# A change to a kernel

A Trainium2 kernel in raw Bass. Each change is traced through the code before it is run; then its result is given, and at the end why.

## The inputs

From the reference program:

~~~python
kernel_name = 'mk_hybrid_d1_jaxref_r8_0df43d'
~~~

The reference program's inputs, by name, type and shape:

~~~text
L0_attn_a_hidden_states: float32 [2, 2048, 128]
L0_attn_a_router_w: float32 [128, 4]
L0_attn_a_router_b: float32 [4]
L0_attn_a_ln_g: float32 [4, 128]
L0_attn_a_ln_b: float32 [4, 128]
L0_attn_a_m_win: float32 [128, 512]
L0_attn_a_m_conv: float32 [4, 256]
L0_attn_a_m_alog: float32 [256]
L0_attn_a_m_wbc: float32 [256, 128]
L0_attn_a_m_wdt: float32 [256]
L0_attn_a_m_dtb: float32 [256]
L0_attn_a_m_dskip: float32 [256]
L0_attn_a_m_wout: float32 [256, 128]
L0_attn_a_tc_theta: float32 []
L0_attn_a_tc_w: float32 [128, 128]
L0_attn_a_tc_b: float32 [128]
L0_attn_a_w_q: float32 [128, 128]
L0_attn_a_w_k: float32 [128, 128]
L0_attn_a_w_v: float32 [128, 128]
L0_attn_a_w_o: float32 [128, 128]
L0_attn_a_wlam_conv: float32 [4, 128]
L0_attn_a_moe_wg: float32 [128, 8]
L0_attn_a_moe_w1: float32 [8, 128, 512]
L0_attn_a_moe_b1: float32 [8, 512]
L0_attn_a_moe_w2: float32 [8, 512, 128]
L0_attn_a_moe_b2: float32 [8, 128]
L0_attn_b_W_q: float32 [128, 128]
L0_attn_b_b_q: float32 [128]
L0_attn_b_W_k: float32 [128, 128]
L0_attn_b_b_k: float32 [128]
L0_attn_b_W_v: float32 [128, 128]
L0_attn_b_b_v: float32 [128]
L0_attn_b_W_o: float32 [128, 128]
L0_attn_b_b_o: float32 [128]
L0_ffn_Wq: float32 [128, 1024]
L0_ffn_bq: float32 [1024]
L0_ffn_Wk: float32 [128, 1024]
L0_ffn_bk: float32 [1024]
L0_ffn_Wv: float32 [128, 1024]
L0_ffn_bv: float32 [1024]
L0_ffn_Wr: float32 [128, 16]
L0_ffn_br: float32 [16]
L0_ffn_Wo: float32 [256, 128]
L0_ffn_bo: float32 [128]
~~~

## The kernel

This version passes the check below. Parts that the changes do not touch are left out, as marked.

~~~python
from contextlib import ExitStack
import numpy as np
import concourse.bass as bass
from concourse import mybir
from concourse.alu_op_type import AluOpType as ALU
F32, BF16, I32 = mybir.dt.float32, mybir.dt.bfloat16, mybir.dt.int32
ACT = mybir.ActivationFunctionType
X = mybir.AxisListType.X
P = 128
D = 128
BANK = 512
NEG_LOG = 7
# ... lines 13 to 20 left out
    def up(self, *event):
        assert self.events[self.raised] == event, (self.events[self.raised], event)
        self.raised += 1
        return self.sem, 1
# ... lines 25 to 55 left out
    before = (o < h).astype(np.float32).reshape(1, 256)
# ... lines 57 to 64 left out
def build(nc, a, out, shape, phases=("H", "M", "T", "C", "D", "E", "F", "E2")):
    NB, S, _ = shape
    NT = S // P
    R = NB * NT
    T, V, A, G, SP = nc.tensor, nc.vector, nc.scalar, nc.gpsimd, nc.sync
    ctx = ExitStack()
    with ctx:
# ... lines 72 to 76 left out
        def signal(name, events):
            events = [e if isinstance(e, tuple) else (e,) for e in events]
            base = totals.get(name, 0)
            totals[name] = base + len(events)
            return Signal(semaphore(name), base, events)
# ... lines 82 to 104 left out
        psum = ctx.enter_context(nc.psum_tensor("psum", [P, 8, BANK], F32))
        bank = lambda k: psum[:, k, :]
# ... lines 107 to 111 left out
        ident = sb(ctx, "ident", [P, P])
# ... lines 113 to 131 left out
        halves = lambda rs, of: [(*r, g) for r in rs for g in range(2 if r[0] == "Co" else 4) if g % 2 in of]
# ... lines 133 to 168 left out
        def pe_turn_group(ph, b, g, bk, src):
            for q in range(4):
                last = T.transpose(bank(bk)[:, q * P:(q + 1) * P], src[:, 4 * g + q, :], ident[:, :])
# ... lines 172 to 175 left out
        def act_channels(ph, b, g, bk, o):
            A.wait_ge(*ch_turned(ph, b, g))
            A.copy(o, bank(bk)).then_inc(*ch_act.up(ph, b, g))
# ... lines 179 to 181 left out
        SP.dma_start(ident[:, :], a["c_ident"]).then_inc(*first.one())
# ... lines 183 to 191 left out
        V.tensor_copy(identb[:, :], ident[:, :])
# ... lines 193 to 248 left out
        def phase_M():
# ... lines 250 to 255 left out
            with ExitStack() as st:
# ... lines 257 to 308 left out
                summed = signal("m_decay_sums", [(b, i, j) for b in bs for i in its for j in range(5)])
# ... lines 310 to 353 left out
                def pe_front(b, i, j):
# ... lines 355 to 365 left out
                    last.then_inc(*summed.up(b, i, j))
                def pe_turn(b, i):
                    bk = pe_misc(b, "turn", i)
                    for c in range(C2):
                        last = T.transpose(bk[:, c * P:(c + 1) * P], xz[:, i, c * P:(c + 1) * P], ident[:, :])
                    last.then_inc(*x_turned.up(b, i))
# ... lines 372 to 397 left out
                def pe_y(b, i):
                    T.wait_ge(*y_done(b, i))
                    bk = pe_misc(b, "y", i)
                    for c in range(C2):
                        last = T.transpose(bk[:, c * P:(c + 1) * P], yy[:, c * P:(c + 1) * P], ident[:, :])
# ... lines 403 to 409 left out
                def pe():
                    enter(T)
                    T.wait_ge(*ld.all())
                    for b in range(NB):
# ... lines 414 to 440 left out
                        for i in range(2):
                            pe_turn(b, i)
# ... lines 443 to 446 left out
                        for i in range(NT):
                            pe_mix(b, i)
                            for j in range(5):
                                if i + 1 < NT:
                                    pe_front(b, i + 1, j)
                                if i + 2 < NT and j == 0:
                                    pe_turn(b, i + 2)
# ... lines 454 to 545 left out
                def act_front(b, i, j):
                    s = i % 2
                    bd = 2 + (5 * i + j) % 2
                    A.wait_ge(*summed(b, i, j))
# ... lines 550 to 558 left out
                def act_turn(b, i):
# ... lines 560 to 562 left out
                    A.copy(xT[:, i % 2], misc_bank("turn", i)[:, 0:C2 * P].rearrange("p (c t) -> p c t", c=C2)).then_inc(*xT_done.up(b, i))
                def act_bc(b, i):
# ... lines 565 to 569 left out
                    A.copy(bctok[:, s, :], misc_bank("bc", i)[:, 0:2 * N])
                    A.copy(bct[:, s], misc_bank("bc", i)[0:N, P:3 * P].rearrange("p (c t) -> p c t", c=2)).then_inc(*bc_done.up(b, i))
                def act_y(b, i):
# ... lines 573 to 575 left out
                    A.copy(yT[:, :, :], misc_bank("y", i)[:, 0:C2 * P].rearrange("p (c t) -> p c t", c=C2)).then_inc(*yT_done.up(b, i))
# ... lines 577 to 650 left out
        def phase_T():
            with ExitStack() as st:
# ... lines 653 to 689 left out
                def dve():
# ... lines 691 to 693 left out
                    half = float(np.float32(np.pi))
                    for b in range(NB):
                        enter(V)
                        if b == 0:
# ... lines 698 to 702 left out
                            vstep(V.tensor_scalar(th[:, :], th[:, :], half, -half, ALU.min, ALU.max))
# ... lines 704 to 741 left out
        def phase_C():
# ... lines 743 to 748 left out
            with ExitStack() as st:
                wqkv = sb(st, "w_qkv", [P, 3 * D])
                wo = sb(st, "w_o", [P, D])
# ... lines 752 to 767 left out
                oT = aT
# ... lines 769 to 773 left out
                summed = signal("wl_sums_made", bs)
# ... lines 775 to 788 left out
                for g in range(HB):
# ... lines 790 to 798 left out
                    for kt in range(CT):
                        for hh in range(4):
                            steps.append(("exp", g, kt, hh))
# ... lines 802 to 821 left out
                quads = [(g, kt) for g in range(HB) for kt in range(CT)]
# ... lines 823 to 830 left out
                units = [(g, kt, hh) for g in range(HB) for kt in range(CT) for hh in range(4)]
                unit_at = {u: n for n, u in enumerate(units)}
                def sp():
# ... lines 834 to 836 left out
                    SP.dma_start(wo[:, :], a["w_o"]).then_inc(*ld.one())
# ... lines 838 to 873 left out
                def pe_exp(b, g, kt, hh):
                    bk = pe_slot(b, ("exp", g, kt, hh))
                    h = (4 * g + hh) % 8
                    for j in range(2):
                        last = T.matmul(bank(bk + j), kT[:, h, kt * P:(kt + 1) * P], qT[:, h, j * BANK:(j + 1) * BANK], start=True, stop=True)
                    last.then_inc(*second_pass.up(b, g, kt, hh))
                def pe_av(b, g, kt, j):
                    if j == 0:
                        T.wait_ge(*exped(b, g, kt, 3))
                        if kt == 0 and g:
                            T.wait_ge(*oc_done(b, g - 1))
                    for hh in range(4):
                        at = unit_at[g, kt, hh] % 8
                        last = T.matmul(bank(6 + j)[32 * hh:32 * hh + HD + 1, :], vp[:, kt, 4 * g + hh, :],
                                        prob[:, at, j * BANK:(j + 1) * BANK], start=(kt == 0), stop=(kt == CT - 1),
                                        skip_group_check=True, tile_position=(0, 32 * hh))
                    last.then_inc(*valued.up(b, g, kt, j))
                def pe_norm(b, g):
                    T.wait_ge(*oc_done(b, g))
                    bk = pe_slot(b, ("norm", g))
                    for q4 in range(2):
                        for q in range(4):
                            t = 4 * q4 + q
                            last = T.transpose(bank(bk + q4)[:, q * P:(q + 1) * P], oc[:, t * P:(t + 1) * P], ident[:, :])
                        last.then_inc(*o_turned.up(b, g, q4))
                def pe():
                    enter(T)
                    T.wait_ge(*ld.all())
                    for b in bs:
# ... lines 903 to 908 left out
                        T.wait_ge(*summed(b))
# ... lines 910 to 916 left out
                        for step in order:
                            kind, at = step[0], step[1:]
                            if kind == "qrow" and at[0] % 4 == 0:
                                g = at[0] // 4
                                if g:
                                    for half in range(2):
                                        pe_av(b, g - 1, CT - 1, half)
                                T.wait_ge(*max_rows(b, g))
                            if kind == "norm" and at[0] == HB - 1:
                                for half in range(2):
                                    pe_av(b, HB - 1, CT - 1, half)
                            if kind == "rows":
                                pe_rows(b, *at)
                            elif kind == "max":
                                pe_max(b, *at)
                            elif kind == "qrow":
                                pe_qrow(b, *at)
                            elif kind == "norm":
                                pe_norm(b, *at)
                            else:
                                g, kt, hh = at
                                if kt == 0 and hh == 0:
                                    T.wait_ge(*q_done(b, 4 * g + 3))
                                if kt and hh in (2, 3):
                                    pe_av(b, g, kt - 1, hh - 2)
# ... lines 942 to 948 left out
                        for j in range(2):
                            T.matmul(bank(2 + j), wo[:, :], oT[:, j * BANK:(j + 1) * BANK], start=True, stop=True).then_inc(*wo_made.up(b, j))
                        T.wait_ge(*conved(b))
                        for g in range(4):
                            for q in range(4):
                                t = 4 * g + q
                                last = T.transpose(bank(4 + g)[:, q * P:(q + 1) * P], cv[:, t * P:(t + 1) * P], ident[:, :])
# ... lines 956 to 965 left out
                def dve():
                    enter(V)
                    for b in bs:
# ... lines 969 to 982 left out
                        V.tensor_tensor(aT[:, :], eo[:, :, 0], eo[:, :, 1], ALU.add).then_inc(*summed.up(b))
                        V.tensor_tensor(dT[:, :], eo[:, :, 0], eo[:, :, 1], ALU.subtract)
                        V.wait_ge(*padded(b))
                        for g in range(CT // 4):
                            ts = slice(4 * g, 4 * g + 4)
# ... lines 988 to 1001 left out
                        for step in order:
# ... lines 1003 to 1007 left out
                            elif kind == "qrow" and at[0] % 4 == 0:
                                g = at[0] // 4
                                hs = slice(4 * g, 4 * g + 4)
# ... lines 1011 to 1023 left out
                            elif kind == "norm":
# ... lines 1025 to 1040 left out
                        dve_channels("Co", b, 0, 0, oT[:, 0:BANK])
# ... lines 1042 to 1062 left out
                def act():
                    enter(A)
                    for b in bs:
# ... lines 1066 to 1071 left out
                        for g in range(CT // 4):
                            ts = slice(4 * g, 4 * g + 4)
                            if g:
                                A.wait_ge(*spread_v(b, g - 1))
                            for q in range(4):
                                i = 4 * g + q
                                A.wait_ge(*projected(b, i))
                                A.copy(qf[:, q, :], bank(4 + i % 4)[:, 0:2 * D])
                                A.copy(vp[:, i, :, 0:HD], bank(4 + i % 4)[:, 2 * D:3 * D].rearrange("p (h x) -> p h x", x=HD)).then_inc(*copied.up(b, i))
                            for n, k, c, turn in turns:
                                if turn in (1, 4):
                                    A.wait_ge(*parted(b, g, n))
                                    last = A.copy(spread_out(k, ts, n, c), part8(n, D * k))
                            last.then_inc(*spread_a.up(b, g))
                        for step in order:
                            kind, at = step[0], step[1:]
                            if kind == "rows":
                                h = at[0]
                                for n, dst in enumerate((qT, kT)):
                                    A.wait_ge(*rows_turned(b, h, n))
                                    A.copy(dst[:, h % 8, :], psum[0:ROWS, slot(*step) + n, :].bitcast(BF16)).then_inc(*rows_done.up(b, h, n))
                            elif kind == "qrow":
                                A.wait_ge(*q_turned(b, *at))
                                A.copy(qT[:, at[0] % 8, :], psum[0:ROWS, slot(*step), :].bitcast(BF16)).then_inc(*q_done.up(b, *at))
                            elif kind == "exp":
# ... lines 1097 to 1103 left out
                        act_channels("Co", b, 1, 1, oT[:, BANK:2 * BANK])
                        leave(A)
                def pool():
# ... lines 1107 to 1111 left out
                    for b in bs:
# ... lines 1113 to 1115 left out
                        for g in range(CT // 4):
                            ts = slice(4 * g, 4 * g + 4)
# ... lines 1118 to 1130 left out
        def phase_D():
# ... lines 1132 to 1135 left out
            with ExitStack() as st:
# ... lines 1137 to 1160 left out
                NU, NGR = len(units), len(groups)
                made = signal("moe_up_made", [(n, f) for n in range(NU) for f in range(FT)])
                gelued = signal("moe_gelu_done", [(n, f) for n in range(NU) for f in range(FT)])
                scaled = signal("moe_h_gated", [(n, f) for n in range(NU) for f in range(FT)])
                down = signal("moe_down_made", range(NU))
# ... lines 1166 to 1177 left out
                for n in range(NU):
# ... lines 1179 to 1186 left out
                def pe_late(*u):
                    n = late_at[u]
                    if n >= 2:
# ... lines 1190 to 1192 left out
                        elif kind == "lg":
                            T.wait_ge(*lg_read(*at))
                        elif kind == "gt":
# ... lines 1196 to 1219 left out
                def pe_route(b):
# ... lines 1221 to 1238 left out
                    T.transpose(bank(pe_late("gt", b))[:, 0:P], gcol[:, :, :].rearrange("p e i -> p (e i)"), ident[:, :]).then_inc(*g_turned.up(b))
# ... lines 1240 to 1254 left out
                def pe_finish(k):
                    T.wait_ge(*y_copied(k))
                    bk = pe_late("fin", k)
                    for q in range(4):
                        last = T.transpose(bank(bk)[:, q * P:(q + 1) * P], yT[:, k % 2, q * P:(q + 1) * P], ident[:, :])
                    last.then_inc(*y_turned.up(k))
                def pe():
# ... lines 1262 to 1281 left out
                    pe_down(NU - 1)
# ... lines 1283 to 1345 left out
                def dve():
# ... lines 1347 to 1350 left out
                    for n in range(NU):
# ... lines 1352 to 1404 left out
                dve()
                act()
                pool()
        def phase_E(tag):
            NHE, HDE, NA = 16, 64, 4
            NPAIR = NA // 2
            SC = 1.0 / float(np.sqrt(HDE))
            NPIECE, NQK = 20, 16
            with ExitStack() as st:
                def buf(name, shp, dt=F32):
                    return sb(st, "f_" + name + "_" + tag, shp, dt)
                wr = buf("wr", [P, NHE])
                br = buf("br", [1, NHE])
                wo = buf("wo", [P, NPAIR, D])
                bo = buf("bo", [P, D])
                before = buf("before", [1, NHE * NHE])
                index = buf("index", [1, NHE])
                ws = buf("wqk", [P, NB, 2, NA, 2, HDE])
                wv = buf("wv", [P, NB, NA, HDE])
                bqk = buf("bqk", [P, NB, 2, NA])
                bv = buf("bv", [P, NB, NA, HDE])
                pooled = buf("pooled", [P, 1])
                d = buf("dist", [1, NHE])
                sc = buf("sc", [1, 2])
                rank = buf("rank", [1, NHE])
                pos = buf("pos", [1, NHE])
                idf = buf("idf", [1, NA])
                idi = buf("idi", [1, NB, NA], I32)
                qk2 = buf("qk", [P, 2, 2, 2, S])
                vt = buf("v", [P, 2, NT, 2, HDE])
                pT = buf("pT", [P, 4, NT, P])
                m2 = buf("m2", [P, 4, 2])
                nm = buf("nm", [P, 4])
                rs = buf("rs", [P, 8, 2])
                oT = buf("oT", [P, 2, P])
                pb = hid[:, :, :].rearrange("p (s i) n -> p s (i n)", s=2)
                cm, eq = (norm[0:1, 2 * n:2 * n + 2, :].rearrange("p a n -> p (a n)").rearrange("p (h o) -> p h o", o=NHE) for n in range(2))
                duos = [(b, jp) for b in range(NB) for jp in range(NPAIR)]
                NP_ = len(duos)
                units = [(n, i, h) for n in range(NP_) for i in range(NT) for h in range(2)]
                NU = len(units)
                UP = 2 * NT
                tiles = range(NU // 2)
                ld = loads("ffn_loads")
                heads = {d_: loads(f"ffn_heads_{d_[0]}_{d_[1]}") for d_ in duos}
                qk = [(n, m) for n in range(NP_) for m in range(NQK)]
                vs = [(n, m) for n in range(NP_) for m in range(NQK, NPIECE)]
                dist = signal("logits_made", range(NB))
                pool_ = signal("ffn_pooled", range(NB))
                dist_read = signal("logits_read", range(NB))
                shifted = signal("logits_shifted", range(NB))
                exped_d = signal("logits_exp", range(NB))
                chosen = signal("ffn_heads_chosen", range(NB))
                biased = signal("ffn_bias_added", range(NB))
                piece = signal("ffn_piece_made", [(n, m) for n in range(NP_) for m in range(NPIECE)])
                qk_done = signal("ffn_qk_done", qk)
                v_done = signal("ffn_v_done", vs)
                scored = signal("ffn_scored", [(u, f) for u in range(NU) for f in range(2)])
# ... lines 1463 to 1471 stand in the diff
                proj = signal("ffn_projected", [(t, h) for t in tiles for h in range(2)])
                summed = signal("ffn_out_added", [(t, h) for t in tiles for h in range(2)])
                def v_at(u):
                    n, i, h = units[u]
                    return 2 * i + h
                last_bank = []
                for u in range(NU + 3):
                    n = units[min(u, NU - 1)][0]
                    m = v_at(min(u, NU - 1))
                    pieces = u < NU and n + 1 < NP_
                    if pieces and m < NPIECE:
                        last_bank.append(("piece", n + 1, m))
                    if u >= 4 and u % 2 == 0:
                        last_bank.append(("proj", (u - 4) // 2))
                    if n == 0 and m == NPIECE + 3 and u < NU:
                        last_bank += [("ch", 1, g) for g in range(4)]
                        last_bank.append(("dist", 1))
                last_at = {u: n for n, u in enumerate(last_bank)}
                def pe_last(*user):
                    n = last_at[user]
                    if n:
                        kind, at = last_bank[n - 1][0], last_bank[n - 1][1:]
                        if kind == "piece":
                            T.wait_ge(*(qk_done if at[1] < NQK else v_done)(*at))
                        elif kind == "proj":
                            T.wait_ge(*summed(*at, 1))
                        elif kind == "dist":
                            T.wait_ge(*dist_read(*at))
                        else:
                            T.wait_ge(*(ch_act if at[1] % 2 else ch_dve)(tag, *at))
                    return 7
                def sp():
                    enter(SP)
                    SP.dma_start(wr[:, :], a["Wr"]).then_inc(*ld.one())
                    SP.dma_start(br[:, :], a["br"].rearrange("(o n) -> o n", o=1)).then_inc(*ld.one())
                    SP.dma_start(wo[:, :, :], a["Wo"].rearrange("(j p) d -> p j d", p=P)).then_inc(*ld.one())
                    SP.dma_start(bo[:, :], bcast(a["bo"], P)).then_inc(*ld.one())
                    SP.dma_start(before[:, :], a["c_before"][0:1, :]).then_inc(*ld.one())
                    SP.dma_start(index[:, :], a["c_index"][0:1, :]).then_inc(*ld.one())
                    for b in range(NB):
                        SP.wait_ge(*chosen(b))
                        for j in range(NA):
                            sel = heads[b, j // 2]
                            hsel = SP.value_load(idi[0:1, b, j:j + 1], min_val=0, max_val=NHE - 1)
                            at = bass.ds(hsel * HDE, HDE)
                            for n, name in enumerate(("Wq", "Wk")):
                                SP.dma_start(ws[:, b, n, j, :, :], wide(a[name][:, at].rearrange("p (o x) -> p o x", o=1), 1, 2)).then_inc(*sel.one())
                            with nc.allow_non_contiguous_dma("one bias per channel"):
                                for n, name in enumerate(("bq", "bk")):
                                    for r in range(2):
                                        SP.dma_start(bqk[64 * r:64 * r + 64, b, n, j:j + 1],
                                                     a[name][at].rearrange("(p o) -> p o", o=1)).then_inc(*sel.one())
                            SP.dma_start(wv[:, b, j, :], a["Wv"][:, at]).then_inc(*sel.one())
                            SP.dma_start(bv[:, b, j, :], wide(a["bv"][at].rearrange("(o n) -> o n", o=1), 0, P)).then_inc(*sel.one())
                    leave(SP)
                def pe_choose(b, banks):
                    T.wait_ge(*ln_out(tag, b))
                    for g in range(4):
                        pe_turn_group(tag, b, g, banks("ch", b, g), norm)
                    T.wait_ge(*pool_(b))
                    if b == 0:
                        T.wait_ge(*ld.all())
                    T.matmul(bank(banks("dist", b))[0:1, 0:NHE], pooled[:, :], wr[:, :], start=True, stop=True).then_inc(*dist.up(b))
                def pe_piece(n, m, bk):
                    b, jp = duos[n]
                    if m == 0:
                        T.wait_ge(*heads[b, jp].all())
                    if m < NQK:
                        g, h, kq = m // 4, m // 2 % 2, m % 2
                        T.matmul(bank(bk), ws[:, b, kq, 2 * jp + h, :, :], chans[:, b, PAD + g * BANK:PAD + (g + 1) * BANK],
                                 start=True, stop=True).then_inc(*piece.up(n, m))
                    else:
                        for q in range(4):
                            t = 4 * (m - NQK) + q
                            last = T.matmul(bank(bk)[:, q * P:(q + 1) * P], chans[:, b, PAD + t * P:PAD + (t + 1) * P],
                                            wv[:, b, 2 * jp:2 * jp + 2, :], start=True, stop=True)
                        last.then_inc(*piece.up(n, m))
                def pe_scores(u):
                    n, i, h = units[u]
                    w = n % 2
                    qs = slice(i * P, (i + 1) * P)
                    if i == 0 and h == 0:
                        T.wait_ge(*qk_done(n, NQK - 1))
                    for f in range(2):
                        if u:
                            T.wait_ge(*exped(u - 1, f))
                        for jj in range(2):
                            cs = slice((f * 2 + jj) * BANK, (f * 2 + jj + 1) * BANK)
                            half = slice(64 * jj, 64 * jj + 64)
# ... lines 1561 to 1580 stand in the diff
                            T.wait_ge(*oT_done(t - 1))
                    for kt in range(half * NT // 2, (half + 1) * NT // 2):
                        for h in range(2):
                            last = T.matmul(bank(6)[64 * h:64 * h + 64, 0:P], vt[:, n % 2, kt, h, :], pT[:, (2 * t + h) % 4, kt, :],
# ... lines 1585 to 1599 stand in the diff
                    pe_choose(0, lambda kind, b, g=4: g)
                    for m in range(NPIECE):
                        if m >= 8:
                            T.wait_ge(*qk_done(0, m - 8))
                        pe_piece(0, m, m % 8)
                    T.wait_ge(*v_done(0, NPIECE - 1))
                    T.wait_ge(*qk_done(0, NQK - 1))
                    pe_scores(0)
                    for u in range(NU + 3):
                        if u + 1 < NU:
                            pe_scores(u + 1)
                        n, m = units[min(u, NU - 1)][0], v_at(min(u, NU - 1))
                        if ("piece", n + 1, m) in last_at and u < NU:
# ... lines 1613 to 1624 stand in the diff
                            pe_choose(1, pe_last)
                    leave(T)
                def dve_choose(b, bank_of):
                    yield from dve_norm(tag, res, norm[:, :, :], b, 1e-5)
                    for g in range(4):
                        if g % 2 == 0:
                            dve_channels(tag, b, g, bank_of("ch", b, g), chan(b, g))
                        yield
                    V.wait_ge(*ch_dve(tag, b, 2))
                    V.wait_ge(*ch_act(tag, b, 3))
                    vstep(V.tensor_reduce(pooled[:, :], chans[:, b, PAD:PAD + S], X, ALU.add))
                    V.tensor_scalar(pooled[:, :], pooled[:, :], 1.0 / S, None, ALU.mult).then_inc(*pool_.up(b))
                    V.wait_ge(*dist(b))
                    if b == 0:
                        V.wait_ge(*ld.all())
                    V.tensor_tensor(d[:, :], bank(bank_of("dist", b))[0:1, 0:NHE], br[:, :], ALU.add).then_inc(*dist_read.up(b))
                    V.wait_ge(*dist_read(b))
                    yield
                    V.tensor_reduce(sc[:, 0:1], d[:, :], X, ALU.max, negate=True).then_inc(*shifted.up(b))
                    yield
                    V.wait_ge(*exped_d(b))
                    vstep(V.tensor_reduce(sc[:, 1:2], d[:, :], X, ALU.add))
                    yield
                    vstep(V.reciprocal(sc[:, 1:2], sc[:, 1:2]))
                    yield
                    vstep(V.tensor_scalar(d[:, :], d[:, :], sc[:, 1:2], None, ALU.mult))
                    yield
                    mine = wide(d[:, :].rearrange("p (h o) -> p h o", o=1), 2, NHE)
                    other = wide(d[:, :].rearrange("p (o h) -> p o h", o=1), 1, NHE)
                    bf = before[:, :].rearrange("p (h o) -> p h o", o=NHE)
                    V.tensor_tensor(cm, other, mine, ALU.is_gt)
                    vstep(V.tensor_tensor(eq, other, mine, ALU.is_equal))
                    yield
                    vstep(V.tensor_tensor(eq, eq, bf, ALU.mult))
                    yield
                    vstep(V.tensor_tensor(cm, cm, eq, ALU.add))
                    yield
                    vstep(V.tensor_reduce(rank[:, :], cm, X, ALU.add))
                    yield
                    vstep(V.tensor_scalar(rank[:, :], rank[:, :], float(NA), None, ALU.is_lt))
                    yield
                    vstep(V.tensor_tensor(cm, wide(rank[:, :].rearrange("p (o h) -> p o h", o=1), 1, NHE), bf, ALU.mult))
                    yield
                    vstep(V.tensor_reduce(pos[:, :], cm, X, ALU.add))
                    yield
                    for j in range(NA):
                        vstep(V.scalar_tensor_tensor(eq[:, j, :], pos[:, :], float(j), rank[:, :], ALU.is_equal, ALU.mult))
                        vstep(V.tensor_tensor(eq[:, j, :], eq[:, j, :], index[:, :], ALU.mult))
                        yield
                    vstep(V.tensor_reduce(idf[:, :], eq[:, 0:NA, :], X, ALU.add))
                    yield
                    V.tensor_copy(idi[:, b, :], idf[:, :]).then_inc(*chosen.up(b))
                    yield
                def dve_piece(n, m, bk):
                    if m < NQK:
                        return
                    b, jp = duos[n]
                    V.wait_ge(*piece(n, m))
                    if m == NQK:
                        V.wait_ge(*heads[b, jp].all())
                        if n >= 2:
                            V.wait_ge(*valued((n - 1) * NT - 1))
                    for q in range(4):
                        last = V.tensor_tensor(vt[:, n % 2, 4 * (m - NQK) + q], bank(bk)[:, q * P:(q + 1) * P].rearrange("p (h x) -> p h x", h=2),
                                               bv[:, b, 2 * jp:2 * jp + 2, :], ALU.add)
                    last.then_inc(*v_done.up(n, m))
                def dve_scores(u):
                    for f in range(2):
                        V.wait_ge(*scored(u, f))
                        if u >= 4 and f == 0:
                            V.wait_ge(*exped(u - 4, 1))
                        last = V.tensor_reduce(m2[:, u % 4, f:f + 1], two(2 * f), X, ALU.max)
                    last.then_inc(*max2.up(u))
                    V.wait_ge(*max2(u))
                    V.tensor_scalar(nm[:, u % 4:u % 4 + 1], m2[:, u % 4, 0:1], m2[:, u % 4, 1:2], -SC, ALU.max, ALU.mult).then_inc(*maxed.up(u))
                def dve_tile(t):
                    V.wait_ge(*valued(t))
                    if t >= 2:
                        V.wait_ge(*proj(t - 2, 1))
                    V.tensor_copy(oT[:, t % 2, :], bank(6)[:, 0:P]).then_inc(*oT_done.up(t))
                    r = rs[:, (2 * t) % 8:(2 * t) % 8 + 2, :]
                    V.wait_ge(*exped(2 * t + 1, 1))
                    vstep(V.tensor_tensor(r[:, :, 0], r[:, :, 0], r[:, :, 1], ALU.add))
# ... lines 1708 to 1716 stand in the diff
                    x = res[:, b * NT + i, :]
                    V.wait_ge(*proj(t, 1))
                    V.wait_ge(*recip(t))
# ... lines 1720 to 1726 stand in the diff
                    enter(V)
                    for _ in dve_choose(0, lambda kind, b, g=4: g):
                        pass
                    V.wait_ge(*dist(0))
                    V.wait_ge(*ch_turned(tag, 0, 3))
                    for m in range(NPIECE):
                        dve_piece(0, m, m % 8)
                    dve_scores(0)
                    beside = dve_choose(1, lambda kind, b, g=4: 7)
                    for u in range(NU + 3):
                        if u + 1 < NU:
                            dve_scores(u + 1)
                        n, m = units[min(u, NU - 1)][0], v_at(min(u, NU - 1))
# ... lines 1740 to 1750 stand in the diff
                            for _ in range(5):
                                next(beside, None)
                            if m == UP - 1:
                                for _ in beside:
                                    pass
                                V.wait_ge(*ch_turned(tag, 1, 3))
                    leave(V)
                def act_choose(b, bank_of):
                    for _ in range(4):
                        yield
                    act_norm(tag, b)
                    for _ in range(6):
                        yield
                    for g in range(4):
                        if g % 2:
                            act_channels(tag, b, g, bank_of("ch", b, g), chan(b, g))
                        yield
                    for _ in range(2):
                        yield
                    A.wait_ge(*shifted(b))
                    A.activation(d[:, :], d[:, :], ACT.Exp, bias=sc[:, 0:1]).then_inc(*exped_d.up(b))
                    yield
                def act_piece(n, m, bk):
                    if m >= NQK:
                        return
                    b, jp = duos[n]
                    g, h, kq = m // 4, m // 2 % 2, m % 2
                    A.wait_ge(*piece(n, m))
                    if m == 0:
                        A.wait_ge(*heads[b, jp].all())
                    A.activation(qk2[:, n % 2, h, kq, g * BANK:(g + 1) * BANK], bank(bk), ACT.Identity,
                                 bias=bqk[:, b, kq, 2 * jp + h:2 * jp + h + 1]).then_inc(*qk_done.up(n, m))
# ... lines 1783 to 1789 stand in the diff
                        A.activation(pb[:, u % 2, f * 2 * BANK:(f + 1) * 2 * BANK], two(2 * f), ACT.Exp, bias=nm[:, u % 4:u % 4 + 1],
                                     scale=SC, accum_out=rs[:, u % 8, f:f + 1]).then_inc(*exped.up(u, f))
                def act_land(u, g):
# ... lines 1793 to 1799 stand in the diff
                        pass
                    A.wait_ge(*dist(0))
                    A.wait_ge(*chosen(0))
                    for m in range(NPIECE):
                        act_piece(0, m, m % 8)
                    act_exps(0)
                    beside = act_choose(1, lambda kind, b, g=4: 7)
                    for u in range(NU):
                        n, m = units[u][0], v_at(u)
                        pieces = n + 1 < NP_
# ... lines 1810 to 1818 stand in the diff
                            if m == UP - 1:
                                for _ in beside:
                                    pass
                                A.wait_ge(*chosen(1))
                    leave(A)
                def pool_bias(b):
                    G.wait_ge(*chosen(b))
                    if b == 0:
                        G.wait_ge(*ld.all())
                    x = res[:, b * NT:(b + 1) * NT, :]
                    G.tensor_tensor(x, x, wide(bo[:, :].rearrange("p (o n) -> p o n", o=1), 1, NT), ALU.add).then_inc(*biased.up(b))
                def pool():
                    enter(G)
                    pool_bias(0)
                    pool_bias(1)
                    leave(G)
                sp()
                pe()
                dve()
                act()
                pool()
        def phase_F():
            HID = a["W_q"].shape[1]
            NH, HD, NG, ROWS = 16, HID // 16, 9, 96
            STEPS = 2 * NH
            with ExitStack() as st:
                w = sb(st, "d_w", [P, 3 * HID])
                bias = sb(st, "d_b", [P, 3, HID])
                wo = sb(st, "d_wo", [P, HID])
                bo = sb(st, "d_bo", [P, HID])
                qf = sb(st, "d_qk", [P, 2, 2 * HID])
                vf = sb(st, "d_v", [P, 3, HID])
                rest = sb(st, "d_rest", [P, 2 * HID])
                part = sb(st, "d_parts", [P, 3, 2 * HID], BF16)
                uq = sb(st, "d_q_rows", [P, 2, NH, ROWS], BF16)
                uk = sb(st, "d_k_rows", [P, 2, NH, ROWS], BF16)
                qT = sb(st, "d_qT", [ROWS, 2, NH * P], BF16)
                kT = sb(st, "d_kT", [ROWS, 2, NH * P], BF16)
                dg = sb(st, "d_diag", [P, 3, NH])
                dj = sb(st, "d_diag_terms", [P, HID])
                mh = sb(st, "d_negmax", [P, 2, NH, 2])
                sh = sb(st, "d_sums", [P, 2, NH, 2])
                mm = sb(st, "d_negmax_all", [P, NH])
                cf = sb(st, "d_coeff", [P, NH, 2])
                junk = sb(st, "d_junk", [P, 3, 2 * BANK], BF16)
                ov = sb(st, "d_out", [P, HID])
                oT = sb(st, "d_oT", [P, HID])
                SCALE = float(1.0 / np.sqrt(np.float32(HID)))
                ld = loads("phase_loads")
                tl = range(R)
                projected = signal("diag_projected", tl)
                biased = signal("diag_biased", tl)
                hi = signal("diag_hi", tl)
                terms = signal("diag_terms", tl)
                rest_done = signal("diag_rest", tl)
                mid = signal("diag_mid", tl)
                diag = signal("diag_diag_scores", tl)
                lo = signal("diag_lo", tl)
                q_spread = signal("diag_q_spread", tl)
                k_spread = signal("diag_k_spread", tl)
                turned = signal("diag_rows_turned", [(t, k) for t in tl for k in range(4)])
# ... lines 1880 to 1883 left out
                summed = signal("diag_exp", range(R * STEPS))
# ... lines 1885 to 1901 left out
                def pe_side(*u):
                    n = side_at[u]
                    if n >= 2:
# ... lines 1905 to 1907 left out
                        elif kind == "turn":
                            T.wait_ge(*o_copied(*at))
                        elif kind == "out":
                            T.wait_ge(*added(*at))
                        elif at[1] == 0:
# ... lines 1913 to 1916 left out
                def sp():
# ... lines 1918 to 1921 left out
                    SP.dma_start(wo[:, :], a["W_o"]).then_inc(*ld.one())
# ... lines 1923 to 1926 left out
                def pe_prep(t):
# ... lines 1928 to 1934 left out
                    for k in range(4):
# ... lines 1936 to 1939 left out
                        for q in range(8):
                            last = T.transpose(rows[:, q * P:(q + 1) * P], u[:, s, 8 * (k % 2) + q, :], identb[:, :])
                            if q == 7:
                                last.then_inc(*turned.up(t, k))
                            if q % 3 == 2:
                                yield
                def pe_score(t, n):
                    s, jb, hf = t % 2, n // 2, n % 2
                    at = t * STEPS + n
                    if at >= 3:
                        T.wait_ge(*summed(at - 3))
# ... lines 1951 to 1955 left out
                def pe_close(t):
# ... lines 1957 to 1959 left out
                    T.transpose(bank(pe_side("turn", t))[:, 0:P], ov[:, :], ident[:, :]).then_inc(*o_turned.up(t))
# ... lines 1961 to 1963 left out
                    T.matmul(bank(pe_side("out", t))[:, 0:D], oT[:, :], wo[:, :], start=True, stop=True).then_inc(*made.up(t))
# ... lines 1965 to 1991 left out
                def dve_prep(t):
# ... lines 1993 to 2015 left out
                    if t >= 2:
                        V.wait_ge(*turned(t - 2, 3))
# ... lines 2018 to 2026 left out
                    V.wait_ge(*turned(t, 0))
# ... lines 2028 to 2036 left out
                def dve_close(t):
                    s = t % 2
                    heads = lambda x: x.rearrange("p (h x) -> p h x", x=HD)
                    V.wait_ge(*summed(t * STEPS + STEPS - 1))
# ... lines 2041 to 2057 left out
                    V.tensor_copy(oT[:, :], bank(side_bank("turn", t))[:, 0:P]).then_inc(*o_copied.up(t))
# ... lines 2059 to 2083 left out
                def act_prep(t):
                    s = t % 2
                    for k in range(1, 4):
                        for _ in range(13 if k == 1 else 2):
                            yield
                        A.wait_ge(*turned(t, k))
# ... lines 2090 to 2093 left out
                        A.copy(dst[:, s, (k % 2) * 8 * P:(k % 2 + 1) * 8 * P], rows).then_inc(*row_act.up(t, k))
                    yield
                def act_score(t, n):
                    at = t * STEPS + n
                    A.wait_ge(*maxed(at))
                    if at >= 3:
                        A.wait_ge(*summed(at - 3))
                    A.activation(junk[:, at % 3, :], two(2 + 2 * (at % 3)), ACT.Exp, bias=mh[:, t % 2, n // 2, n % 2:n % 2 + 1],
                                 accum_out=sh[:, t % 2, n // 2, n % 2:n % 2 + 1]).then_inc(*summed.up(at))
# ... lines 2103 to 2121 left out
                def pool_prep(t):
# ... lines 2123 to 2133 left out
                    if t >= 2:
                        G.wait_ge(*turned(t - 2, 3))
# ... lines 2136 to 2183 left out
~~~

## The check

Each version is built for the chip and then run in the instruction-level simulator with its race detector on. The run must end, and the outputs must be finite and agree with the reference within bounds. A version can fail by a data race, a semaphore race, a deadlock, NaN or inf, wrong values, a read of memory that it has not written, or a refusal by the build. The simulator fills memory that was never written with NaN and refuses most reads of bytes that still belong to an earlier tile.

## Change 1, to the kernel above

~~~diff
--- before.py
+++ after.py
@@ -1463,9 +1463,9 @@
                 max2 = signal("ffn_max_halves", range(NU))
                 maxed = signal("ffn_max_done", range(NU))
                 exped = signal("ffn_exp_done", [(u, f) for u in range(NU) for f in range(2)])
-                turned = signal("ffn_p_turned", [(u, g) for u in range(NU) for g in range(4)])
-                pT_act = signal("ffn_pT_act", [(u, g) for u in range(NU) for g in (0, 1)])
-                pT_dve = signal("ffn_pT_dve", [(u, g) for u in range(NU) for g in (2, 3)])
+                turned = signal("ffn_p_turned", [(u, g) for u in range(NU) for g in range(2)])
+                pT_act = signal("ffn_pT_act", [(u, g) for u in range(NU) for g in range(2)])
+                pT_dve = signal("ffn_pT_dve", [(u, g) for u in range(NU) for g in range(2)])
                 valued = signal("ffn_valued", tiles)
                 oT_done = signal("ffn_oT_done", tiles)
                 recip = signal("ffn_recip_done", tiles)
@@ -1561,20 +1561,23 @@
                             last = T.matmul(bank(2 * f + jj), qk2[half, w, h, 0, qs], qk2[half, w, h, 1, cs], start=True, stop=True)
                         last.then_inc(*scored.up(u, f))
                 def pe_turn(u, g):
-                    if g >= 2:
-                        T.wait_ge(*pT_act(u, g - 2))
-                    elif u:
-                        T.wait_ge(*pT_dve(u - 1, g + 2))
+                    if u or g:
+                        last_use = (u, 0) if g else (u - 1, 1)
+                        T.wait_ge(*pT_act(*last_use))
+                        T.wait_ge(*pT_dve(*last_use))
                     if g == 0:
                         T.wait_ge(*exped(u, 1))
-                    for q in range(4):
-                        last = T.transpose(bank(4 + g % 2)[:, q * P:(q + 1) * P], pb[:, u % 2, (4 * g + q) * P:(4 * g + q + 1) * P], ident[:, :])
+                    for q in range(8):
+                        kt = 8 * g + q
+                        for r in range(2):
+                            half = slice(64 * r, 64 * r + 64)
+                            last = T.transpose(bank(4 + r)[:, q * 64:(q + 1) * 64], pb[half, u % 2, kt * P:(kt + 1) * P], ident[half, half])
                     last.then_inc(*turned.up(u, g))
                 def pe_av(t, half):
                     n, i, _ = units[2 * t]
                     if half == 0:
                         T.wait_ge(*pT_act(2 * t + 1, 1))
-                        T.wait_ge(*pT_dve(2 * t + 1, 3))
+                        T.wait_ge(*pT_dve(2 * t + 1, 1))
                         if i == 0:
                             T.wait_ge(*v_done(n, NPIECE - 1))
                         if t:
@@ -1585,15 +1588,16 @@
                                             start=(kt == 0), stop=(kt == NT - 1), skip_group_check=True, tile_position=(0, 64 * h))
                     if half == 1:
                         last.then_inc(*valued.up(t))
+                out_at = lambda h: bank(7 - h)[:, h * D:(h + 1) * D]
                 def pe_project(t):
                     n, i, _ = units[2 * t]
                     jp = duos[n][1]
                     T.wait_ge(*oT_done(t))
-                    bk = pe_last("proj", t)
+                    pe_last("proj", t)
+                    if t:
+                        T.wait_ge(*summed(t - 1, 1))
                     for h in range(2):
-                        if h:
-                            T.wait_ge(*proj(t, 0))
-                        T.matmul(bank(bk)[:, h * D:(h + 1) * D], oT[64 * h:64 * h + 64, t % 2, :], wo[64 * h:64 * h + 64, jp, :],
+                        T.matmul(out_at(h), oT[64 * h:64 * h + 64, t % 2, :], wo[64 * h:64 * h + 64, jp, :],
                                  start=True, stop=True).then_inc(*proj.up(t, h))
                 def pe():
                     enter(T)
@@ -1613,12 +1617,10 @@
                             pe_piece(n + 1, m, pe_last("piece", n + 1, m))
                         if u < NU:
                             pe_turn(u, 0)
-                            pe_turn(u, 1)
                         if u >= 2 and u - 2 < NU:
                             pe_av((u - 2) // 2, u % 2)
                         if u < NU:
-                            pe_turn(u, 2)
-                            pe_turn(u, 3)
+                            pe_turn(u, 1)
                         if u >= 4 and u % 2 == 0:
                             pe_project((u - 4) // 2)
                         if n == 0 and m == NPIECE + 3 and u < NU:
@@ -1708,9 +1710,9 @@
                     V.reciprocal(r[:, :, 0], r[:, :, 0]).then_inc(*recip.up(t))
                 def dve_land(u, g):
                     V.wait_ge(*turned(u, g))
-                    if u >= 4 and g == 2:
+                    if u >= 4 and g == 0:
                         V.wait_ge(*valued(u // 2 - 2))
-                    V.tensor_copy(pT[:, u % 4, 4 * g:4 * g + 4, :].rearrange("p q n -> p (q n)"), bank(4 + g % 2)).then_inc(*pT_dve.up(u, g))
+                    V.tensor_copy(pT[:, u % 4, 8 * g:8 * g + 8, 64:P], bank(5).rearrange("p (q n) -> p q n", n=64)).then_inc(*pT_dve.up(u, g))
                 def dve_project(t):
                     n, i, _ = units[2 * t]
                     b, jp = duos[n]
@@ -1720,7 +1722,7 @@
                     if i == 0 and jp == 0:
                         V.wait_ge(*biased(b))
                     for h in range(2):
-                        V.scalar_tensor_tensor(x, bank(7)[:, h * D:(h + 1) * D], rs[:, (2 * t + h) % 8, 0:1], x, ALU.mult, ALU.add).then_inc(*summed.up(t, h))
+                        V.scalar_tensor_tensor(x, out_at(h), rs[:, (2 * t + h) % 8, 0:1], x, ALU.mult, ALU.add).then_inc(*summed.up(t, h))
                         if h == 0:
                             V.wait_ge(*summed(t, 0))
                 def dve():
@@ -1740,11 +1742,12 @@
                         pieces = u < NU and n + 1 < NP_
                         if pieces and m < NPIECE:
                             dve_piece(n + 1, m, 7)
+                        if u < NU:
+                            dve_land(u, 0)
                         if u >= 2 and u - 2 < NU and u % 2:
                             dve_tile((u - 2) // 2)
                         if u < NU:
-                            dve_land(u, 2)
-                            dve_land(u, 3)
+                            dve_land(u, 1)
                         if u >= 4 and u % 2 == 0:
                             dve_project((u - 4) // 2)
                         if u < NU and n == 0 and m > NPIECE:
@@ -1783,7 +1786,7 @@
                 def act_exps(u):
                     A.wait_ge(*maxed(u))
                     if u >= 2:
-                        A.wait_ge(*turned(u - 2, 3))
+                        A.wait_ge(*turned(u - 2, 1))
                     if u >= 8:
                         A.wait_ge(*summed((u - 8) // 2, 1))
                     for f in range(2):
@@ -1793,7 +1796,7 @@
                     A.wait_ge(*turned(u, g))
                     if u >= 4 and g == 0:
                         A.wait_ge(*valued(u // 2 - 2))
-                    A.copy(pT[:, u % 4, 4 * g:4 * g + 4, :].rearrange("p q n -> p (q n)"), bank(4 + g % 2)).then_inc(*pT_act.up(u, g))
+                    A.copy(pT[:, u % 4, 8 * g:8 * g + 8, 0:64], bank(4).rearrange("p (q n) -> p q n", n=64)).then_inc(*pT_act.up(u, g))
                 def act():
                     enter(A)
                     for _ in act_choose(0, lambda kind, b, g=4: g):
@@ -1810,9 +1813,9 @@
                         if pieces and m < NPIECE:
                             act_piece(n + 1, m, 7)
                         act_land(u, 0)
-                        act_land(u, 1)
                         if u + 1 < NU:
                             act_exps(u + 1)
+                        act_land(u, 1)
                         if n == 0 and m > NPIECE:
                             for _ in range(5):
                                 next(beside, None)
~~~

### Trace

1. The hunks, in order.
- Signals: `turned`, `pT_act` and `pT_dve` each become two events per unit, g in 0 and 1.
- `pe_turn`: sixteen transposes of 64 query rows each. Row half 0 goes to bank 4 and half 1 to bank 5. `pe_av` now waits on `pT_dve(2t+1, 1)`.
- `out_at(h)` = `bank(7 - h)[:, h*D:(h+1)*D]`. Head 0 goes to bank 7 columns 0-127, head 1 to bank 6 columns 128-255. The `proj(t, 0)` wait goes and a `summed(t-1, 1)` wait comes.
- PE loop: `pe_turn(u,0)`, `pe_av`, `pe_turn(u,1)`, `pe_project`.
- `dve_land`: bank 5 into columns 64-127 of `pT`.
- `dve_project` reads `out_at(h)`.
- DVE loop: `dve_land(u,0)` comes before `dve_tile`, `dve_land(u,1)` after it.
- `act_exps` waits `turned(u-2, 1)`.
- `act_land`: bank 4 into columns 0-63. ACT loop: `act_land(u,1)` comes after `act_exps(u+1)`.

2. Signals. PE raises `turned` as (u,0), (u,1). ACT raises `pT_act` as (u,0), (u,1), and DVE raises `pT_dve` the same way. These match the new lists, so the assertion in `up` holds. The last `turned` event of a unit is g = 1, which is what `act_exps` now names. This closes.

3. Transpose shapes. `pb[half, u % 2, kt*P:(kt+1)*P]` is [64, 128], `ident[half, half]` is [64, 64], and the output `bank(4 + r)[:, q*64:(q+1)*64]` is [128, 64]. The diagonal block of `ident` at 64:128 is itself an identity and starts on the same partition as the data. q = 7 ends at column 512, exactly the bank. With g = 0, kt runs 0-7, and with g = 1 it runs 8-15; `qk2` in four 512-wide groups gives S = 2048 and NT = 16. The two row tiles go to different banks, which is what the Trainium skill's PSUM page asks of row tiles. The single increment is on the r = 1, q = 7 transpose. The TensorE page says matmuls end in program order, so bank 4 is finished as well. This closes.

4. Reuse of banks 4 and 5. `pe_turn(u,1)` waits `pT_act(u,0)` and `pT_dve(u,0)`. `pe_turn(u,0)` waits both (u-1,1) events. Each bank has one reader, which has finished before the next write. ACT and DVE read different banks. This closes.

5. `pT`. ACT writes columns 0-63 and DVE columns 64-127 of kt 8g..8g+7, so all 16 by 128 are written per unit. The [128, 512] bank is viewed as [p, 8, 64], matching the destination. `pe_av(t,0)` at u = 2t+2 waits event (2t+1, 1) of both, and the earlier unit 2t precedes it in each engine's order. Slot reuse at u = 4 waits `valued(0)` on both engines at g = 0. This closes.

6. Could the moved waits form a cycle? Take u = 5.
- PE: scores(6), turn(5,0), av(1,1), turn(5,1).
- DVE: scores(6), land(5,0), tile(1), land(5,1). `tile(1)` needs `valued(1)`, which av(1,1) raises before turn(5,1).
- ACT: land(5,0), exps(6), land(5,1). exps(6) needs `maxed(6)` and `turned(4,1)`, both earlier.
At u = 4, `pe_project(0)` needs `oT_done(0)`, made by DVE at u = 3. `summed(t-1,1)` comes from DVE two trips earlier. No cycle appears.

7. Bank 6 now has two users. `pe_av` accumulates into `bank(6)[64h:64h+64, 0:P]` with `start=(kt == 0)`, and its sixteen kt are split over two trips: `half` 0 does kt 0-7 at even u, `half` 1 does kt 8-15 at the next odd u. Does anything with `start=True` land in bank 6 between them?
 - u = 2: av(0,0); no project. u = 3: av(0,1). Tile 0 is intact.
 - u = 4: turn(4,0), av(1,0) for kt 0-7, turn(4,1), project(0).
 - u = 5: scores(6), possibly a piece, turn(5,0), av(1,1) for kt 8-15.
 So project(0) sits inside tile 1's open group. Its h = 1 matmul writes `bank(6)[:, 128:256]` with `start=True, stop=True` over all 128 partitions (the stationary operand `oT[64:128, ...]` has 128 columns).

8. Do disjoint columns protect it? The PSUM page states that a `first_mm` matmul clears the written-bits of the whole 2 KiB bank on every quadrant it writes, whichever columns it touches. The four quadrants are all written, so the bits of columns 0-127 are cleared too. At u = 5 the kt = 8 matmul of each h has `start=False`, finds clear bits and overwrites. kt 9-15 then accumulate. The sum over kt 0-7 is lost, with finite data and no error from the chip. `skip_group_check=True` on the av matmuls also tells the group check not to look at them.

9. Does it repeat? At u = 2t+2 with t ≥ 1, av(t,0) is followed by project(t-1), and av(t,1) comes at u = 2t+3. Every tile from 1 to the last loses half of its keys. `rs` still holds sums over all keys, so the weighted value is about half of its terms over the full denominator. `dve_tile` copies this into `oT`, and project adds it into `res`. A large error results on nearly every token.

10. Is there also a race in bank 6? `dve_project(t-1)` reads `bank(6)[:, 128:256]` after `proj(t-1,1)`; av(t,1) writes bank 6 a trip later. While pieces run, the next `pe_last("piece", ...)` waits `summed(t-1,1)`. For m ≥ 20, or in the last duo, no printed wait orders them: turn(u+1,0) waits `pT_dve(u,1)`, which DVE raises before `dve_project`. The bytes are disjoint, and scores(u+2) plus sixteen transposes lie in between on PE, so an overlap in time is possible but unlikely. The two DVE reads are short.

11. `dve_tile(t)` reads bank 6 columns 0-127 after `valued(t)`. The next PE write there is av(t+1,0), which waits `oT_done(t)` under `if t`. project(t-1) at u = 2t+2 precedes av(t,1), so it does not meet this read. This closes. The h = 0 and h = 1 matmuls of project are different row tiles in banks 7 and 6, so dropping the wait between them is safe by itself.

12. Ranking. The cleared written-bits of step 8 are certain on every schedule, since PE order alone makes them, and they leave finite wrong sums from tile 1 on. The bank 6 overlap of step 10 depends on timing and on disjoint columns being judged by bank. The forecast is that the run ends with finite outputs that differ from the reference.

Verdict before the run: it gives wrong values (chance of passing: 4 in 100).

### Result

The version failed with a data race.

~~~text
PsumBankConflict: PSUM bank conflict (core 0): PE WRITE(psum) and the earlier DVE READ(psum) both use PSUM bank 6, partitions 0-31, and nothing orders them: the earlier instruction is DVE instruction #1804 and engine PE is only synchronized with DVE instructions through #1802.
Prior Instruction I-21599 : DVE TensorScalarPtr wait:S[ffn_out_added]>=17 out=[dt.float32@residual_set+1024:[[4096, 128], [1, 128]]] in=[dt.float32@psum_set+3200:[[4096, 128], [1, 128]], dt.float32@f_rs_E_set+2:[[16, 128], [1, 1]], dt.float32@residual_set+1024:[[4096, 128], [1, 128]]] op0=AluOpType.mult reverse0=False op1=AluOpType.add reverse1=False apply_transpose=False is_tensor_scalar_addr=False is_scalar_tensor_tensor=True is_tensor_tensor_scan=False negate_second_output=False  update:S[ffn_out_added]++1
Current Instruction I-14197 :  PE Matmult out=[dt.float32@psum_set+3072:[[4096, 64], [1, 128]]] in=[dt.float32@f_pT_E_set+5120:[[8192, 128], [1, 128]], dt.float32@f_v_E_set+1024:[[4096, 128], [1, 64]]] start_tensor_calc=False stop_tensor_calc=False tile_size=(128, 64) tile_position=(0, 0) 
~~~

## Trying a fix

Step 10 found this race: summed>=17 names tile 8's head 1 read of bank 6 (#1804), kt 8 at psum_set+3072 is av(9,1), and PE knows DVE through #1802. Step 8's lost sums share the line. Returning `out_at` to bank 7, with `proj(t, 0)` between row tiles, cures both.

~~~diff
--- before.py
+++ after.py
@@ -1589,5 +1589,5 @@
                     if half == 1:
                         last.then_inc(*valued.up(t))
-                out_at = lambda h: bank(7 - h)[:, h * D:(h + 1) * D]
+                out_at = lambda h: bank(7)[:, h * D:(h + 1) * D]
                 def pe_project(t):
                     n, i, _ = units[2 * t]
@@ -1598,4 +1598,6 @@
                         T.wait_ge(*summed(t - 1, 1))
                     for h in range(2):
+                        if h:
+                            T.wait_ge(*proj(t, 0))
                         T.matmul(out_at(h), oT[64 * h:64 * h + 64, t % 2, :], wo[64 * h:64 * h + 64, jp, :],
                                  start=True, stop=True).then_inc(*proj.up(t, h))
~~~

Bank 6 belongs to `pe_av` and `dve_tile` alone again, so no start clears an open group and no projection read meets it. In bank 7, `pe_last` orders every next user behind `summed(t, 1)`, and the restored wait separates the two row tiles. The split transposes and landings stay. The remaining risk is a fault in those after tile 9, where the run had stopped; the traced waits show none, so a pass is likely. Chance of passing: 91 in 100.

The patched version passed the check.

The pass confirms that with head 1 back in bank 7 the race detector finds no unordered access and the values agree within the bounds; the patched version was not run on a chip. It cures the fault and gives up the two heads' projections side by side. The kept `summed(t - 1, 1)` wait is redundant beside `pe_last`. "Bank 6 belongs to `pe_av` and `dve_tile` alone" holds in the unit loop; `pe_piece(0, m, m % 8)` uses it earlier.

## Why change 1 failed

The PSUM page decides the case: two engines on one bank and quadrant must be ordered, disjoint columns included. Before the change `pe_last` guarded every projection's bank. In bank 6, only a piece's `pe_last`, in trips with m below 20 outside the last duo (up to u = 19 in the first), happened to cover the read.

A chip collides only if the accesses overlap in time, which was not run. By the same page it is harmed anyway through the open group's cleared written-bits.

The trace in hindsight. Step 12 went wrong. Step 10 had the bank and the range ("For m ≥ 20, or in the last duo, no printed wait orders them"), then called an overlap "possible but unlikely"; step 12 ranked it second because it depends on timing and on "disjoint columns being judged by bank".

Accesses to disjoint columns of one bank and quadrant can still collide. The race detector asks whether a wait orders the pair, not how many transposes lie between, so the missing order is as certain as the lost bits. Wrong values show only when outputs are compared, after the run; the conflict stops the run at u = 21. Putting t = 9 into step 10's own condition gives that trip.

Steps 7 to 9 stand as a real second fault by the PSUM page, from tile 1 on; the run stopped before any comparison, so no result shows its effect. The patched version does not have it: its project writes only bank 7, and no other start falls inside a value group.

To carry over. When an output moves into a PSUM bank that another group is accumulating in, check by bank and quadrant both the written-bits of the open group and a semaphore path from each read to the next PE write, including trips where an incidental wait such as a piece's `pe_last` no longer runs. Under a race detector, an unordered pair is met before wrong values are compared.
